# A change to a kernel

A Trainium2 kernel in raw Bass. Each change is traced through the code before it is run; then its result is given, and at the end why.

## The inputs

The reference program's inputs, by name, type and shape:

~~~text
x: float32 [32, 32, 256]
ctx_1024: float32 [32, 257, 256]
mask_1x1xSxS2_ik1: int32 [1, 1, 32, 257]
L0_xattn_wq: float32 [256, 256]
L0_xattn_bq: float32 [256]
L0_xattn_wk: float32 [256, 256]
L0_xattn_bk: float32 [256]
L0_xattn_wv: float32 [256, 256]
L0_xattn_bv: float32 [256]
L0_xattn_wo: float32 [256, 256]
L0_xattn_bo: float32 [256]
L0_attn_Wq: float32 [256, 256]
L0_attn_Wk: float32 [256, 256]
L0_attn_Wv: float32 [256, 256]
L0_attn_norm_w: float32 [8, 32]
L0_attn_Wo: float32 [256, 256]
L0_attn_bo: float32 [256]
L0_attn_diff_weight: float32 []
L0_ffn_router_w: float32 [8, 256]
L0_ffn_gate_w: float32 [8, 256, 512]
L0_ffn_gate_b: float32 [8, 512]
L0_ffn_up_w: float32 [8, 256, 512]
L0_ffn_up_b: float32 [8, 512]
L0_ffn_down_w: float32 [8, 512, 256]
L0_ffn_down_b: float32 [8, 256]
~~~

## The kernel

This version passes the check below. Parts that the changes do not touch are left out, as marked.

~~~python
from contextlib import ExitStack
import concourse.bass as bass
from concourse import mybir
ALU = mybir.AluOpType
ACT = mybir.ActivationFunctionType
AX = mybir.AxisListType
F32 = mybir.dt.float32
I32 = mybir.dt.int32
U32 = mybir.dt.uint32
P = 128
D = 256
DC = D // P
B = 32
S = 32
K = 257
KM = 256
KT = KM // P
H = 16
HD = D // H
GH = P // S
G = H // GH
HH = H // DC
T = B * S // P
BT = P // S
E = 8
F = 512
FT = F // P
TOK = B * S
TOPK = 2
# ... lines 30 to 37 stand in the diff
NCH = TOK // 512
MASKED = 10000.0
BIG = 3.0e38
# ... lines 41 to 47 stand in the diff
    def __call__(self, ins):
        self.n += 1
        ins.then_inc(self.sem, 1)
        self.eng.wait_ge(self.sem, self.base + self.n)
def tile_loop(eng, steps, per_tile, body):
# ... lines 53 to 63 stand in the diff
                      v_tail_d, expert_x, slots, out):
    with ExitStack() as ctx:
        def sb(name, shape, dt=F32):
            return ctx.enter_context(nc.sbuf_tensor(name, shape, dt))
        def sem(name):
            return ctx.enter_context(nc.semaphore(name))
        bank = [ctx.enter_context(nc.psum_tensor(f"bank{i}", [P, 512], F32)) for i in range(8)]
# ... lines 71 to 76 left out
        neg_half = sb("neg_half", [P, T])
# ... lines 78 to 80 left out
        sq, sk, sv, so = (sb(n, [P, DC, D]) for n in ("sq", "sk", "sv", "so"))
        wr = sb("wr", [P, DC, E])
        cols = sb("cols", [P, 4, DC])
# ... lines 84 to 87 left out
        one_m_dw = sb("one_m_dw", [P, 1])
# ... lines 89 to 93 left out
        mask_i = sb("mask_i", [P, K], I32)
        masked = sb("masked", [P, K])
# ... lines 96 to 122 left out
        at = [0]
        def piece(n):
            at[0] += n
            assert at[0] <= work.shape[1], at[0]
            return work[:, at[0] - n:at[0]]
        s_m = [piece(K) for g in range(G)]
# ... lines 129 to 141 stand in the diff
        q_flat = qT[:, :, :].rearrange("p c n -> p (c n)")
        bias_b = [q_flat[:, i * 2 * F:(i + 1) * 2 * F].rearrange("p (f n k) -> p n f k", f=FT, n=2)
# ... lines 144 to 156 left out
        o_sum = sb("o_sum", [P, DC, P])
        oT = sb("oT", [P, DC, P])
        x1 = sb("x1", [P, D])
        x1b = sb("x1b", [P, D])
        x1b_last = sb("x1b_last", [P, D])
        stats = sb("stats", [P, 6])
        mv = sb("mv", [P, 2])
        rstd = sb("rstd", [P, 1])
        xn1 = sb("xn1", [P, D])
        xn1T = sb("xn1T", [P, DC, P])
        qk1 = sb("qk1", [P, 2, DC, P])
# ... lines 168 to 176 left out
        o1T = sb("o1T", [P, DC, P])
        o1_sq = sb("o1_sq", [P, DC, P])
        ms = sb("ms", [P, 1])
        rms = sb("rms", [P, 1])
# ... lines 181 to 184 left out
        xn2 = sb("xn2", [P, D])
# ... lines 186 to 193 left out
        chosen_sum = sb("chosen_sum", [P, E])
# ... lines 195 to 204 left out
        before = sb("before", [P, P])
        ones_sq = sb("ones_sq", [P, P])
# ... lines 207 to 211 left out
        slot_f = sb("slot_f", [P, TOPK])
        slot_u = sb("slot_u", [P, TOPK], U32)
# ... lines 214 to 219 stand in the diff
        block_no = sb("block_no", [P, NB])
        count_i = sb("count_i", [P, E], I32)
# ... lines 222 to 227 left out
        whole = sb("whole", [P, E])
        early = sb("early", [P, E])
        done = sb("done", [P, E])
        base = sb("base", [P, E])
# ... lines 232 to 238 left out
        small_in, wq_in, wk_in, wv_in, wo_in, self_in, tail_in = (
            sem(n) for n in ("small_in", "wq_in", "wk_in", "wv_in", "wo_in", "self_in", "tail_in"))
        x_in = [sem(f"x_in{i}") for i in range(2)]
# ... lines 242 to 250 stand in the diff
        rows_in = [sem(f"rows_in{i}") for i in range(2)]
        bias_in = [sem(f"bias_in{i}") for i in range(2)]
        pool_steps, dve_steps, act_steps = sem("pool_steps"), sem("dve_steps"), sem("act_steps")
# ... lines 254 to 258 left out
        k_ps, k_evac, v_ps, v_evac, batch_ready = (
            sem(n) for n in ("k_ps", "k_evac", "v_ps", "v_evac", "batch_ready"))
        s_ps, s_masked, exp_done, inv_ready = (sem(n) for n in ("s_ps", "s_masked", "exp_done", "inv_ready"))
        bias_ps, bias_ready = sem("bias_ps"), sem("bias_ready")
        head_dims_ready = sem("head_dims_ready")
        pT_ps, pT0_evac, pT1_evac, o_ps, o_evac = (
            sem(n) for n in ("pT_ps", "pT0_evac", "pT1_evac", "o_ps", "o_evac"))
        spread_ready, spread_ps, oT_ready = (sem(n) for n in ("spread_ready", "spread_ps", "oT_ready"))
        y_ps, var1_ready, rstd1_ready, xn1_ready, x1T_ps, x1T_evac = (
            sem(n) for n in ("y_ps", "var1_ready", "rstd1_ready", "xn1_ready", "x1T_ps", "x1T_evac"))
        qk1_ps, qk1_evac, q1_bd_ready, v1_ps, v1_evac, s1_ps = (
            sem(n) for n in ("qk1_ps", "qk1_evac", "q1_bd_ready", "v1_ps", "v1_evac", "s1_ps"))
        s1_ready, exp1_done, attT_ready, o1_ps, o1_evac, y1_ps, ms_ready, rms_ready = (
            sem(n) for n in ("s1_ready", "exp1_done", "attT_ready", "o1_ps", "o1_evac", "y1_ps", "ms_ready", "rms_ready"))
        var2_ready, rstd2_ready, xn2_ready, x2T_ps, x2T_evac, lg_ps, lg_evac = (
            sem(n) for n in ("var2_ready", "rstd2_ready", "xn2_ready", "x2T_ps", "x2T_evac", "lg_ps", "lg_evac"))
        lg_centred, lg_exp, chosen_ready, gates_ready, rank_ps, gT_ready, slots_ready, seed_ps, y0_ready = (
            sem(n) for n in ("lg_centred", "lg_exp", "chosen_ready", "gates_ready", "rank_ps", "gT_ready",
                             "slots_ready", "seed_ps", "y0_ready"))
        q1_bd_half_ready = sem("q1_bd_half_ready")
        p1_fac_ready, att_ready = sem("p1_fac_ready"), sem("att_ready")
        zeros_ready, count_ps, table_ready = (sem(n) for n in ("zeros_ready", "count_ps", "table_ready"))
        xgT_ps, xgT_evac, gate_ps, gate_ready, up_ps, up_ready = (
            sem(n) for n in ("xgT_ps", "xgT_evac", "gate_ps", "gate_ready", "up_ps", "up_ready"))
# ... lines 283 to 285 left out
        def settle(eng):
            eng.nop(nofuse=True)
# ... lines 288 to 291 left out
        def _(sp):
# ... lines 293 to 322 left out
            def load_expert(e, part, signal):
                at_e = (E - 1 - e) * EW + part * DC * F
                src, n = ((gate_w, DC), (up_w, DC), (down_w, FT))[part]
                sp.dma_start(arena[:, bass.ds(at_e, DC * F)].rearrange("p (c f) -> p c f", c=n),
                             src.rearrange("e (c p) f -> p e c f", p=P)[:, bass.ds(e, 1), :, :].squeeze(1)
                             ).then_inc(signal, 16)
            def store_xn2(t, signal):
                sp.wait_ge(xn2_ready, t + 1)
                sp.dma_start(expert_x[bass.ds(t * P, P), :], xn2[:, :]).then_inc(signal, 16)
            def store_y0(t, signal):
                sp.wait_ge(y0_ready, t + 1)
                sp.dma_start(out[bass.ds(t * P, P), :], y0[:, :]).then_inc(signal, 16)
# ... lines 335 to 344 left out
            def load_ids(n):
                if n >= 3:
                    sp.wait_ge(xgT_ps, n - 2)
                row = sp.value_load(table[0:1, 2, n:n + 1], min_val=0, max_val=SLOTS - P)
                sp.dma_start(ids_i[:, n, :], slots[bass.ds(row, P), :]).then_inc(ids_in[n % 3], 16)
# ... lines 350 to 367 left out
            with sp.Fori(3, 7) as s:
                body(s)
                for part in range(3):
# ... lines 371 to 410 stand in the diff
        @block.gpsimd
        def _(pool):
# ... lines 413 to 452 left out
            def prepare_ahead(t, j):
                b = t * BT + j
                if not (isinstance(b, int) and b == 0):
                    pool.wait_ge(s_ps, 4 * b)
                prepare(b + BT - 1, (j - 1) % BT)
# ... lines 458 to 485 left out
            def close_att(t):
                pool.wait_ge(p1_fac_ready, t - 1)
                step(g.tensor_tensor(s1[:, :, :], s1[:, :, :],
                                     p1_fac[:, :].unsqueeze(2).to_broadcast([P, H, S]), ALU.mult))
                p1_v = s1[:, :, :].rearrange("p (h i) k -> p h i k", i=2)
# ... lines 491 to 499 stand in the diff
                step(g.tensor_scalar(rstd2[:, :], mv2[:, 1:2], LN_EPS, None, ALU.add))
                g.tensor_tensor(rstd2[:, :], rstd2[:, :], neg_half[:, 0:1], ALU.pow).then_inc(rstd2_ready, 1)
            def close_slots(t, signal):
                pool.wait_ge(slots_ready, t - 1)
# ... lines 504 to 529 left out
            def body(t, cross, attend, close):
# ... lines 531 to 534 left out
                if close:
# ... lines 536 to 542 stand in the diff
                if attend:
                    attend_rstd(t)
# ... lines 545 to 593 stand in the diff
        @block.tensor
        def _(pe):
            step = Steps(pe, None)
            mm = nc.tensor.matmul
            def first(t, n=0):
# ... lines 599 to 697 left out
            def weigh(t, j):
# ... lines 699 to 712 left out
                ins.then_inc(o_ps, 1)
# ... lines 714 to 727 stand in the diff
                if n in NSTAGE:
                    pe.wait_ge(table_ready, NSTAGE.index(n) + 2)
                return pe.value_load(table[0:1, 1, n:n + 1], min_val=0, max_val=(E - 1) * EW)
            def block_gate(n, w):
# ... lines 732 to 738 left out
            def block_up(n, w):
                if n >= 1:
                    pe.wait_ge(up_ready, n)
                for c in range(DC):
                    ins = mm(bank[1][:, :], xgT[:, c, :], arena[:, bass.ds(w + (DC + c) * F, F)],
                             start=(c == 0), stop=(c == DC - 1))
                ins.then_inc(up_ps, 1)
# ... lines 746 to 760 left out
            def close_weigh(t):
# ... lines 762 to 770 left out
                             attT_bd[:, h, :, :].rearrange("p b q -> p (b q)"), start=True, stop=True)
# ... lines 772 to 780 stand in the diff
            def turn_rows(to, rows, ready, count, done):
                pe.wait_ge(ready, count)
                for c in range(DC):
                    ins = nc.tensor.transpose(to[:, c * P:(c + 1) * P], rows[:, c * P:(c + 1) * P], ident[:, :])
                ins.then_inc(done, 1)
            def close_route(t):
                aside = place(t)
                pe.wait_ge(x2T_evac, t - 1)
                for c in range(DC):
                    ins = mm(aside[:, 0:E], xn2T[:, c, :], wr[:, c, :], start=(c == 0), stop=(c == DC - 1))
                ins.then_inc(lg_ps, 1)
# ... lines 792 to 800 left out
            def close_seed(t):
                aside = place(t)
                pe.wait_ge(gT_ready, t - 1)
                mm(aside[:, 0:D], gatesT[:, :], bd_r[:, :], start=True, stop=True).then_inc(seed_ps, 1)
# ... lines 805 to 818 left out
            def attend_qk(t):
                if first(t, 1):
                    pe.wait_ge(self_in, 16 * 8)
                pe.wait_ge(x1T_evac, t)
                for n, w in enumerate((sq, sk)):
                    for oc in range(DC):
                        for c in range(DC):
# ... lines 826 to 831 stand in the diff
                    ins = mm(misc[:, 0:D], xn1T[:, c, :], sv[:, c, :], start=(c == 0), stop=(c == DC - 1))
                ins.then_inc(v1_ps, 1)
            def attend_scores(t):
                pe.wait_ge(v1_evac, t)
# ... lines 836 to 841 stand in the diff
                                 q1_bd[:, c, b, :, :].rearrange("p h q -> p (h q)"), start=True, stop=True)
                ins.then_inc(s1_ps, 1)
            def body(t, cross, attend, close):
                for j in range(BT):
# ... lines 846 to 856 left out
                    if j == 1 and close:
# ... lines 858 to 863 stand in the diff
                        turn_rows(place(t), xn2, xn2_ready, t - 1, x2T_ps)
# ... lines 865 to 873 left out
                    if j == 2 and attend:
# ... lines 875 to 954 stand in the diff
        @block.scalar
        def _(act):
# ... lines 957 to 965 left out
# ... lines 966 to 976 stand in the diff
                a.copy(hT, bank[3][:, :].rearrange("p (f k) -> p f k", f=FT)).then_inc(hT_evac, 1)
            def halves_of(bk):
                return bk[:, 0:D].rearrange("p (c k) -> p c k", c=DC)
# ... lines 980 to 982 left out
            def close_lg_exp(t):
                act.wait_ge(lg_centred, t - 1)
                a.activation(lg_e[:, :], lg_c[:, :], ACT.Exp, accum_out=lg_sum[:, :]).then_inc(lg_exp, 1)
            def close_x2T(t, aside):
                act.wait_ge(x2T_ps, t - 1)
                a.copy(xn2T[:, :, :], halves_of(aside)).then_inc(x2T_evac, 1)
            def close_o1(t, aside):
                act.wait_ge(o1_ps, t - 1)
                a.copy(o1T[:, :, :], halves_of(aside)).then_inc(o1_evac, 1)
                a.activation(o1_sq[:, :, :], halves_of(aside), ACT.Square).then_inc(o1_evac, 1)
            def attend_x1T(t):
                act.wait_ge(x1T_ps, t)
                a.copy(xn1T[:, :, :], halves_of(bank[7])).then_inc(x1T_evac, 1)
            def attend_qk(t):
# ... lines 997 to 1002 stand in the diff
            def attend_exp(t):
                act.wait_ge(s1_ready, t)
                a.activation(s1[:, :, :], s1[:, :, :], ACT.Exp).then_inc(exp1_done, 1)
            def body(t, cross, attend, close):
                for j in range(BT):
# ... lines 1008 to 1023 left out
                    for g in range(G):
                        act.wait_ge(s_masked, 4 * b + g + 1)
                        if g == 0 and not (isinstance(b, int) and b < 2):
                            act.wait_ge(spread_ready, b - 1)
                        a.activation(p_exp[i][:, g, :], s_m[g][:, :], ACT.Exp, bias=s_min[:, g:g + 1], scale=-1.0,
                                     accum_out=p_sum[i][:, g:g + 1]).then_inc(exp_done, 1)
                        if g == 1 and j == 2 and close:
# ... lines 1031 to 1037 stand in the diff
                        if g == 3 and j == 2 and attend:
# ... lines 1039 to 1068 stand in the diff
                block_turned(n)
        @block.vector
        def _(dve):
# ... lines 1072 to 1130 left out
            def prepare_self():
# ... lines 1132 to 1135 left out
                dve.wait_ge(self_in, 16 * 8)
# ... lines 1137 to 1143 stand in the diff
                dve.wait_ge(s_ps, 4 * b + g + 1)
                if not (isinstance(b, int) and b == 0):
                    dve.wait_ge(exp_done, 4 * (b - 1) + g + 1)
# ... lines 1147 to 1150 left out
            def invert_sums(b, i):
                dve.wait_ge(exp_done, 4 * b)
# ... lines 1153 to 1166 stand in the diff
                settle(dve)
                w.bn_aggr(m[:, :], st[:, :]).then_inc(ready, 1)
            def make_table(first, after):
# ... lines 1170 to 1186 left out
                w.tensor_scalar(table[:, 1, first:after], b_expert[:, 0:blocks], float(-EW), float((E - 1) * EW),
# ... lines 1188 to 1203 stand in the diff
                    step(w.tensor_tensor(done[:, :], done[:, :], early[:, :], ALU.add))
            def block_gate(n):
                dve.wait_ge(gate_ps, n + 1)
# ... lines 1207 to 1217 stand in the diff
            def block_hidden(n):
                dve.wait_ge(up_ready, n + 1)
                dve.wait_ge(silu_done, n + 1)
                if n >= 1:
                    dve.wait_ge(hT_ps, n)
                w.tensor_tensor(h_rows, u_rows, silu, ALU.mult).then_inc(h_ready, 1)
            def block_weigh(n):
                dve.wait_ge(down_ps, n + 1)
                dve.wait_ge(ids_in[n % 3], 16 * (n // 3 + 1))
                if n >= 2:
                    dve.wait_ge(rows_added, 16 * (n - 1))
                w.tensor_scalar(y_rows[n % 2], bank[4][:, 0:D], ids[:, n, 1:2], None, ALU.mult).then_inc(y_ready, 1)
# ... lines 1230 to 1237 left out
            def close_turn(t):
                dve.wait_ge(att_ready, t - 1)
                for q in range(BT):
                    ins = w.transpose(attT_bd[32 * q:32 * q + 32, :, q, :], att[32 * q:32 * q + 32, :, :])
                ins.then_inc(attT_ready, 1)
            def close_ms(t, aside):
                dve.wait_ge(y1_ps, t - 1)
                w.tensor_scalar(ms[:, :], aside[:, D:D + 1], 1.0 / D, RMS_EPS, ALU.mult, ALU.add).then_inc(ms_ready, 1)
# ... lines 1246 to 1281 left out
            def close_rank(t, aside):
                dve.wait_ge(rank_ps, t - 1)
                step(w.tensor_tensor(pos[:, :], aside[:, 0:E], region[:, :], ALU.add))
                w.tensor_copy(gatesT[:, :], aside[0:E, P:2 * P]).then_inc(gT_ready, 1)
# ... lines 1286 to 1302 left out
            def close_y0(t, aside):
# ... lines 1304 to 1306 left out
                elif not (isinstance(t, int) and t <= 2):
                    dve.wait_ge(y0_stored, 16 * (t - 2))
                w.tensor_tensor(y0[:, :], aside[:, 0:D], x2[:, :], ALU.add).then_inc(y0_ready, 1)
            def attend_x1(t, x1b):
# ... lines 1311 to 1318 stand in the diff
                                ).then_inc(xn1_ready, 1)
            def attend_softmax(t):
# ... lines 1321 to 1326 left out
            def turn1(b):
                dve.wait_ge(pT_ps, 2 * b)
                w.tensor_copy(pT[1][:, :, :], bank[5][:, :].rearrange("p (k n) -> p k n", k=KT)).then_inc(pT1_evac, 1)
# ... lines 1330 to 1335 left out
            def body(t, cross, attend, close):
                aside = bank[1]
                for j in range(BT):
# ... lines 1339 to 1343 left out
                    if j == 0 and close:
# ... lines 1345 to 1350 stand in the diff
                    mask_scores(t, j, 1)
# ... lines 1352 to 1357 left out
                    if j == 3 and close:
# ... lines 1359 to 1450 stand in the diff
                block_hidden(n)
# ... lines 1452 to 1460 left out
    ins = {
        "x": a["x"].reshape(TOK, D),
        "ctxT": ctx.transpose(2, 0, 1),
        "ctx_tailT": ctx[:, KM, :].T,
        "mask": a["mask_1x1xSxS2_ik1"].reshape(S, K),
        "wqT": a["L0_xattn_wq"].T, "wkT": a["L0_xattn_wk"].T, "wvT": a["L0_xattn_wv"].T,
# ... lines 1467 to 1492 left out
~~~

## The check

Each version is built for the chip and then run in the instruction-level simulator with its race detector on. The run must end, and the outputs must be finite and agree with the reference within bounds. A version can fail by a data race, a semaphore race, a deadlock, NaN or inf, wrong values, a read of memory that it has not written, or a refusal by the build. The simulator fills memory that was never written with NaN and refuses most reads of bytes that still belong to an earlier tile.

## Change 1, to the kernel above

~~~diff
--- before.py
+++ after.py
@@ -30,8 +30,8 @@
 REGION = TOK
 NB = (TOK * TOPK + E * (P - 1)) // P
 TA = T - 2
-NSTAGE = [-(-(TOPK * P * t - E * (P - 1)) // P) for t in (TA, TA + 1)] + [NB]
-assert NSTAGE == [5, 7, 23]
+NSTAGE = [-(-(TOPK * P * t - E * (P - 1)) // P) for t in (TA - 1, TA, TA + 1)] + [NB]
+assert NSTAGE == [3, 5, 7, 23]
 SLOTS = (E - 1) * REGION + max(REGION, NB * P)
 EW = (2 * DC * F + FT * D)
 LATE = 1
@@ -41,7 +41,7 @@
 LN_EPS = 1e-5
 RMS_EPS = 1.1920928955078125e-07
 QSCALE = HD ** -0.5
-POOL_STEPS, DVE_STEPS = 4, 27
+POOL_STEPS, DVE_STEPS = 3, 27
 class Steps:
     def __init__(self, eng, sem):
         self.eng, self.sem, self.n, self.base = eng, sem, 0, 0
@@ -53,11 +53,14 @@
     body(0, True, False, False)
     body(1, True, True, False)
     before = steps.n
-    with eng.Fori(2, T) as t:
+    with eng.Fori(2, T - 1) as t:
         steps.base, steps.n = (t - 2) * per_tile + before, 0
         body(t, True, True, True)
         assert steps.n == per_tile, (steps.sem, steps.n)
-    steps.base, steps.n = 0, before + (T - 2) * per_tile
+    steps.base, steps.n = 0, before + (T - 3) * per_tile
+    body(T - 1, True, True, True)
+def is_last(t):
+    return isinstance(t, int) and t == T - 1
 def perceiver_program(nc, x, ctxT, ctx_tailT, mask, wqT, wkT, wvT, columns, woT, bo,
                       sqT, skT, svT, soT, sbo, diff_weight,
                       routerT, gate_w, gate_b, up_w, up_b, down_w, down_b, empty_slots,
@@ -129,13 +132,16 @@
         p_exp = [piece(G * K).rearrange("p (g k) -> p g k", g=G) for j in range(2)]
         pT = [piece(KT * 2 * P).rearrange("p (k n) -> p k n", k=KT) for c in range(DC)]
         at[0] = 0
-        xg = [piece(D) for _ in range(2)]
-        xgT = piece(D).rearrange("p (c k) -> p c k", c=DC)
-        y_rows = [piece(D) for _ in range(2)]
+        xg = [masked[:, 0:D], mask_i[:, 0:D].bitcast(F32)]
         g_rows = piece(F)
+        at[0] = 2 * K
+        h_rows = piece(F)
+        at[0] = G * K
         u_rows = piece(F)
         silu = piece(F)
-        h_rows = piece(F)
+        at[0] = 2 * G * K
+        y_rows = [piece(D) for _ in range(2)]
+        at[0] = 3 * G * K
         hT = piece(F).rearrange("p (f k) -> p f k", f=FT)
         x_all = sb("x_all", [P, T, D])
         qT = sb("qT", [P, DC, TOK + P])
@@ -214,6 +220,7 @@
         entry = sb("entry", [P, TOPK, 2])
         entry_i = entry[:, :, :].bitcast(I32)
         zeros = sb("zeros", [P, D])
+        xgT = zeros[:, :].rearrange("p (c k) -> p c k", c=DC)
         y0 = sb("y0", [P, D])
         up_to = sb("up_to", [P, E, E])
         block_i = sb("block_i", [P, NB], I32)
@@ -242,9 +249,11 @@
         cols_in, ones_ready = sem("cols_in"), sem("ones_ready")
         mask_in = sem("mask_in")
         ctx_in = [sem(f"ctx_in{j}") for j in range(BT)]
-        experts_in, late_in, empty_in, pads_in, xn2_stored, y0_stored, slots_stored, bias_stored, rows_added = (
-            sem(n) for n in ("experts_in", "late_in", "empty_in", "pads_in", "xn2_stored", "y0_stored",
+        experts_in, empty_in, pads_in, xn2_stored, y0_stored, slots_stored, bias_stored, rows_added = (
+            sem(n) for n in ("experts_in", "empty_in", "pads_in", "xn2_stored", "y0_stored",
                              "slots_stored", "bias_stored", "rows_added"))
+        late_in = [sem(f"late_in{i}") for i in range(3)]
+        k1_ps, k1_evac, count_taken = sem("k1_ps"), sem("k1_evac"), sem("count_taken")
         last_xn2_stored, last_y0_stored, last_slots_stored = (
             sem(n) for n in ("last_xn2_stored", "last_y0_stored", "last_slots_stored"))
         ids_in = [sem(f"ids_in{i}") for i in range(3)]
@@ -371,40 +380,43 @@
                     load_expert(s, part, experts_in)
             body(7)
             sp.wait_ge(v_ps, B - 2)
-            load_expert(E - 1, 0, late_in)
+            load_expert(E - 1, 0, late_in[0])
             store_xn2(TA - 1, xn2_stored)
-            sp.wait_ge(v_ps, B)
-            load_expert(E - 1, 1, late_in)
-            sp.wait_ge(s_ps, 4 * (B - 1))
-            load_expert(E - 1, 2, late_in)
-            store_y0(TA - 1, y0_stored)
             sp.wait_ge(bias_stored, 16 * BT)
-            sp.wait_ge(batch_ready, B + BT - 1)
-            sp.wait_ge(slots_stored, 16 * TOPK * TA)
+            sp.wait_ge(batch_ready, B)
+            sp.wait_ge(slots_stored, 16 * TOPK * (TA - 1))
             sp.wait_ge(table_ready, 1)
             load_ids(0)
             load_bias(0)
             load_ids(1)
             load_bias(1)
             load_ids(2)
-            store_xn2(TA, last_xn2_stored)
+            sp.wait_ge(v_ps, B)
+            load_expert(E - 1, 1, late_in[1])
+            sp.wait_ge(s_ps, 4 * (B - 1))
+            load_expert(E - 1, 2, late_in[2])
+            store_y0(TA - 1, y0_stored)
+            load_bias(2)
+            sp.wait_ge(slots_stored, 16 * TOPK * TA)
+            sp.wait_ge(table_ready, 2)
             load_ids(3)
-            load_bias(2)
             load_ids(4)
             load_bias(3)
+            store_xn2(TA, last_xn2_stored)
             load_bias(4)
-            store_xn2(TA + 1, last_xn2_stored)
             store_y0(TA, last_y0_stored)
             sp.wait_ge(last_slots_stored, 16 * TOPK)
-            sp.wait_ge(table_ready, 2)
-            for n in range(NSTAGE[0], NSTAGE[1]):
+            sp.wait_ge(table_ready, 3)
+            load_ids(5)
+            load_ids(6)
+            load_bias(5)
+            store_xn2(TA + 1, last_xn2_stored)
+            load_bias(6)
+            sp.wait_ge(last_slots_stored, 16 * TOPK * 2)
+            sp.wait_ge(table_ready, 4)
+            for n in range(NSTAGE[2], NB):
                 load_ids(n)
-                load_bias(n)
-            sp.wait_ge(last_slots_stored, 16 * TOPK * 2)
-            sp.wait_ge(table_ready, 3)
-            for n in range(NSTAGE[1], NB):
-                load_ids(n)
-                if n == NSTAGE[1]:
+                if n == NSTAGE[2]:
                     store_y0(TA + 1, last_y0_stored)
                 load_bias(n)
             sp.wait_ge(rows_added, 16 * NB)
@@ -491,9 +503,7 @@
                 g.tensor_tensor(att[:, :, :], p1_v[:, :, 0, :], p1_v[:, :, 1, :], ALU.add).then_inc(att_ready, 1)
             def close_rms(t):
                 pool.wait_ge(ms_ready, t - 1)
-                step(g.tensor_tensor(rms[:, :], ms[:, :], neg_half[:, 0:1], ALU.pow))
-                settle(pool)
-                g.tensor_scalar(rms[:, :], rms[:, :], one_m_dw[:, 0:1], None, ALU.mult).then_inc(rms_ready, 1)
+                g.tensor_tensor(rms[:, :], ms[:, :], neg_half[:, 0:1], ALU.pow).then_inc(rms_ready, 1)
             def close_rstd(t):
                 pool.wait_ge(var2_ready, t - 1)
                 settle(pool)
@@ -536,7 +546,8 @@
                     close_att(t)
                 if cross:
                     spread_batch(t, 0)
-                    prepare_ahead(t, 1)
+                    if not is_last(t):
+                        prepare_ahead(t, 1)
                 if close:
                     close_rms(t)
                     close_rstd(t)
@@ -545,49 +556,58 @@
                 if cross:
                     add_bias(t)
                     spread_batch(t, 1)
-                    prepare_ahead(t, 2)
+                    if not is_last(t):
+                        prepare_ahead(t, 2)
                 if attend:
                     attend_queries(t, DC)
+                if is_last(t):
+                    pool.wait_ge(pads_in, 32 * (1 + T - TA))
+                    pool.wait_ge(xn2_stored, 16 * (TA - 1))
+                    gather(0)
+                    gather(1)
                 if cross:
                     spread_batch(t, 2)
-                    prepare_ahead(t, 3)
-                if close:
+                    if not is_last(t):
+                        prepare_ahead(t, 3)
+                if close and not is_last(t):
                     close_slots(t, slots_stored)
             pool.wait_ge(empty_in, 16)
             tile_loop(pool, step, POOL_STEPS, body)
+            gather(2)
             spread_batch(T - 1, BT - 1)
             close_att(T)
-            pool.wait_ge(pads_in, 32 * (1 + T - TA))
-            pool.wait_ge(xn2_stored, 16 * TA)
+            close_slots(T - 1, slots_stored)
             attend_rstd(T)
             close_rms(T)
-            gather(0)
+            pool.wait_ge(xn2_stored, 16 * TA)
+            gather(3)
+            gather(4)
             close_rstd(T)
-            gather(1)
-            pool.wait_ge(y0_stored, 16 * TA)
+            pool.wait_ge(y0_stored, 16 * (TA - 1))
+            add(0)
             attend_queries(T, 1)
-            gather(2)
-            gather(3)
+            add(1)
             close_att(T + 1)
-            add(0)
             close_slots(T, last_slots_stored)
-            gather(4)
             close_rms(T + 1)
+            add(2)
             close_rstd(T + 1)
-            add(1)
             pool.wait_ge(last_xn2_stored, 16)
             gather(5)
             gather(6)
-            add(2)
-            close_slots(T + 1, last_slots_stored)
+            pool.wait_ge(y0_stored, 16 * TA)
             add(3)
             add(4)
+            close_slots(T + 1, last_slots_stored)
             pool.wait_ge(last_xn2_stored, 32)
             gather(7)
+            gather(8)
+            pool.wait_ge(last_y0_stored, 16)
+            add(5)
+            gather(9)
+            add(6)
             pool.wait_ge(last_y0_stored, 32)
-            add(5)
-            gather(8)
-            for n in range(6, NB):
+            for n in range(7, NB):
                 if n + 3 < NB:
                     gather(n + 3)
                 add(n)
@@ -714,14 +734,15 @@
             misc = bank[7]
             def place(t):
                 return {T: bank[2], T + 1: bank[7]}.get(t, bank[1]) if isinstance(t, int) else bank[1]
-            def count_choices(to):
-                mm(to[:, 0:E], ones_sq[:, :], chosen_sum[:, :], start=True, stop=True).then_inc(count_ps, 1)
+            def count_choices():
+                mm(bank[6][:, D:D + E], ones_sq[:, :], chosen_sum[:, :], start=True, stop=True).then_inc(count_ps, 1)
             def block_rows(n):
                 pe.wait_ge(rows_in[n % 2], 16 * (n // 2 + 1))
                 if n >= 1:
                     pe.wait_ge(xgT_evac, n)
+                to = bank[5] if n else bank[0]
                 for c in range(DC):
-                    ins = nc.tensor.transpose(bank[5][:, c * P:(c + 1) * P], xg[n % 2][:, c * P:(c + 1) * P],
+                    ins = nc.tensor.transpose(to[:, c * P:(c + 1) * P], xg[n % 2][:, c * P:(c + 1) * P],
                                               ident[:, :])
                 ins.then_inc(xgT_ps, 1)
             def block_weights(n):
@@ -772,9 +793,10 @@
                 ins.then_inc(o1_ps, 1)
             def close_project(t):
                 aside = place(t)
-                pe.wait_ge(o1_evac, 2 * (t - 1))
+                pe.wait_ge(o1_evac, 2 * t - 3)
                 for c in range(DC):
                     mm(aside[:, 0:D], o1T[:, c, :], so[:, c, :], start=(c == 0), stop=(c == DC - 1))
+                pe.wait_ge(o1_evac, 2 * (t - 1))
                 for c in range(DC):
                     ins = mm(aside[:, D:D + 1], o1_sq[:, c, :], ones_col[:, :], start=(c == 0), stop=(c == DC - 1))
                 ins.then_inc(y1_ps, 1)
@@ -826,6 +848,13 @@
                             ins = mm(misc[:, (n * DC + oc) * P:(n * DC + oc + 1) * P],
                                      w[:, c, oc * P:(oc + 1) * P], xn1T[:, c, :], start=(c == 0), stop=(c == DC - 1))
                 ins.then_inc(qk1_ps, 1)
+            def attend_half(to, w, done):
+                pe.wait_ge(x1T_evac, T)
+                for oc in range(DC):
+                    for c in range(DC):
+                        ins = mm(to[:, oc * P:(oc + 1) * P], w[:, c, oc * P:(oc + 1) * P], xn1T[:, c, :],
+                                 start=(c == 0), stop=(c == DC - 1))
+                ins.then_inc(done, 1)
             def attend_v(t):
                 pe.wait_ge(qk1_evac, t)
                 for c in range(DC):
@@ -836,6 +865,7 @@
                 pe.wait_ge(q1_bd_ready, t)
                 if isinstance(t, int) and t == T:
                     pe.wait_ge(q1_bd_half_ready, 1)
+                    pe.wait_ge(k1_evac, 1)
                 for c in range(DC):
                     for b in range(BT):
                         ins = mm(misc[32 * b:32 * b + 32, c * 256:(c + 1) * 256], qk1[:, 1, c, b * S:(b + 1) * S],
@@ -858,6 +888,9 @@
                         close_project(t)
                     if j == 3 and close:
                         close_rank(t)
+                    if j == 3 and is_last(t):
+                        pe.wait_ge(k_evac, B)
+                        block_rows(0)
                     if j == 2 and attend:
                         turn_rows(misc, xn1, xn1_ready, t, x1T_ps)
                     if j == 2 and close:
@@ -875,80 +908,97 @@
                         attend_v(t)
                     if j == 0 and attend:
                         attend_spread(t)
+                    if j == 0 and is_last(t):
+                        pe.wait_ge(slots_ready, TA - 1)
+                        pe.wait_ge(o_evac, t * BT - 1)
+                        count_choices()
                     if has_prev:
                         weigh(pt, pj)
                     if j == 0 and close:
                         close_weigh(t)
-                    if j == 3 and close:
+                    if j == 3 and close and not is_last(t):
                         close_seed(t)
             tile_loop(pe, step, 0, body)
-            pe.wait_ge(slots_ready, TA)
-            pe.wait_ge(k_evac, B)
-            count_choices(bank[0])
             turn(T - 1, BT - 1, 0)
+            pe.wait_ge(table_ready, 1)
+            w = block_weights(0)
+            pe.wait_ge(experts_in, 48 * (E - LATE))
+            pe.wait_ge(late_in[0], 16)
+            block_gate(0, w)
+            close_seed(T - 1)
             turn(T - 1, BT - 1, 1)
+            pe.wait_ge(late_in[1], 16)
+            pe.wait_ge(y0_ready, TA)
+            block_up(0, w)
             weigh(T - 1, BT - 1)
             attend_spread(T)
+            pe.wait_ge(pT1_evac, B)
+            block_rows(1)
+            w_last, w = w, block_weights(1)
+            block_turn(0)
+            block_gate(1, w)
+            pe.wait_ge(slots_ready, TA)
+            pe.wait_ge(o_evac, B)
+            count_choices()
+            block_rows(2)
             attend_project(T)
             close_weigh(T)
+            block_up(1, w)
             close_project(T)
+            pe.wait_ge(late_in[2], 16)
+            block_down(0, w_last)
+            w_last, w = w, block_weights(2)
+            block_gate(2, w)
             turn_rows(misc, xn1, xn1_ready, T, x1T_ps)
-            attend_qk(T)
+            block_up(2, w)
+            attend_half(misc, sq, qk1_ps)
+            block_turn(1)
+            pe.wait_ge(count_taken, 2)
+            attend_half(bank[6], sk, k1_ps)
+            turn_rows(place(T), xn2, xn2_ready, T - 1, x2T_ps)
             attend_v(T)
-            pe.wait_ge(table_ready, 1)
-            w = block_weights(0)
-            turn_rows(place(T), xn2, xn2_ready, T - 1, x2T_ps)
-            block_rows(0)
-            pe.wait_ge(experts_in, 48 * (E - LATE))
-            pe.wait_ge(late_in, 48 * LATE)
-            block_gate(0, w)
+            block_rows(3)
             close_route(T)
-            block_up(0, w)
-            block_rows(1)
-            block_turn(0)
+            block_down(1, w_last)
             attend_scores(T)
+            w_last, w = w, block_weights(3)
+            block_rows(4)
+            block_gate(3, w)
+            block_turn(2)
+            block_up(3, w)
             close_rank(T)
-            w_last, w = w, block_weights(1)
-            block_gate(1, w)
-            block_up(1, w)
-            block_down(0, w_last)
-            block_rows(2)
-            block_turn(1)
+            block_down(2, w_last)
             close_seed(T)
-            pe.wait_ge(slots_ready, T - 1)
-            count_choices(bank[6])
-            w_last, w = w, block_weights(2)
-            close_weigh(T + 1)
-            block_gate(2, w)
-            close_project(T + 1)
-            block_up(2, w)
-            block_down(1, w_last)
-            block_rows(3)
-            block_turn(2)
-            w_last, w = w, block_weights(3)
-            turn_rows(place(T + 1), xn2, xn2_ready, T, x2T_ps)
-            block_gate(3, w)
-            close_route(T + 1)
-            block_up(3, w)
-            block_down(2, w_last)
-            block_rows(4)
-            block_turn(3)
             w_last, w = w, block_weights(4)
             block_gate(4, w)
+            pe.wait_ge(slots_ready, T - 1)
+            count_choices()
+            block_up(4, w)
+            close_weigh(T + 1)
+            close_project(T + 1)
+            block_turn(3)
+            block_down(3, w_last)
+            turn_rows(place(T + 1), xn2, xn2_ready, T, x2T_ps)
+            block_rows(5)
+            close_route(T + 1)
+            block_turn(4)
+            block_down(4, w)
+            w = block_weights(5)
             close_rank(T + 1)
-            block_up(4, w)
-            block_down(3, w_last)
+            block_gate(5, w)
+            pe.wait_ge(slots_ready, T)
+            count_choices()
+            block_up(5, w)
             close_seed(T + 1)
-            pe.wait_ge(slots_ready, T)
-            count_choices(bank[6])
-            block_rows(5)
-            block_turn(4)
-            for n in range(5, NB):
-                w_last, w = w, block_weights(n)
+            w_last, w = w, block_weights(6)
+            block_rows(6)
+            block_turn(5)
+            for n in range(6, NB):
                 block_gate(n, w)
                 block_up(n, w)
                 block_down(n - 1, w_last)
                 if n + 1 < NB:
+                    w_last, w = w, block_weights(n + 1)
                     block_rows(n + 1)
                 block_turn(n)
             block_down(NB - 1, w)
@@ -966,11 +1016,16 @@
             act.wait_ge(tails_evac, 1)
             def block_rows(n):
                 act.wait_ge(xgT_ps, n + 1)
-                a.copy(xgT, bank[5][:, 0:D].rearrange("p (c k) -> p c k", c=DC)).then_inc(xgT_evac, 1)
+                if n == 0:
+                    act.wait_ge(pads_in, 32 * (1 + T - TA))
+                a.copy(xgT, (bank[5] if n else bank[0])[:, 0:D].rearrange("p (c k) -> p c k", c=DC)
+                       ).then_inc(xgT_evac, 1)
             def block_silu(n):
                 act.wait_ge(gate_ready, n + 1)
                 if n >= 1:
                     act.wait_ge(h_ready, n)
+                else:
+                    act.wait_ge(spread_ready, B - 1)
                 a.activation(silu, g_rows, ACT.Silu).then_inc(silu_done, 1)
             def block_turned(n):
                 act.wait_ge(hT_ps, n + 1)
@@ -997,6 +1052,10 @@
                 act.wait_ge(qk1_ps, t)
                 a.activation(qk1[:, :, :, :], bank[7][:, :].rearrange("p (n c k) -> p n c k", n=2, c=DC),
                              ACT.Copy, scale=QSCALE ** 0.5).then_inc(qk1_evac, 1)
+            def attend_half(n, ready, signal):
+                act.wait_ge(ready, T if n == 0 else 1)
+                a.activation(qk1[:, n, :, :], halves_of(bank[6] if n else bank[7]), ACT.Copy, scale=QSCALE ** 0.5
+                             ).then_inc(signal, 1)
             def attend_v(t):
                 act.wait_ge(v1_ps, t)
                 a.copy(v1[:, :], bank[7][:, 0:D]).then_inc(v1_evac, 1)
@@ -1031,7 +1090,9 @@
                             close_x2T(t, bank[1])
                         if g == 1 and j == 2 and attend:
                             attend_qk(t)
-                        if g == 3 and j == 3 and attend:
+                        if g == 1 and j == 3 and is_last(t):
+                            block_rows(0)
+                        if g == 3 and j == 3 and attend and not is_last(t):
                             attend_exp(t)
                         if g == 1 and j == 0 and close:
                             close_o1(t, bank[1])
@@ -1039,30 +1100,39 @@
                             attend_v(t)
             tile_loop(act, Steps(act, act_steps), 0, body)
             turn0(B)
-            close_o1(T, bank[2])
-            attend_x1T(T)
-            attend_qk(T)
-            attend_v(T)
-            close_x2T(T, bank[2])
-            block_rows(0)
+            act.wait_ge(pT_ps, 2 * B)
+            a.copy(pT[1][:, :, :], bank[5][:, :].rearrange("p (k n) -> p k n", k=KT)).then_inc(pT1_evac, 1)
+            attend_exp(T - 1)
             block_silu(0)
-            close_lg_exp(T)
             block_rows(1)
             block_turned(0)
-            attend_exp(T)
+            close_o1(T, bank[2])
             block_silu(1)
             block_rows(2)
+            attend_x1T(T)
+            attend_half(0, qk1_ps, qk1_evac)
             block_turned(1)
-            close_o1(T + 1, bank[7])
+            attend_half(1, k1_ps, k1_evac)
+            close_x2T(T, bank[2])
+            attend_v(T)
             block_silu(2)
             block_rows(3)
+            close_lg_exp(T)
             block_turned(2)
-            close_x2T(T + 1, bank[7])
+            attend_exp(T)
             block_silu(3)
             block_rows(4)
+            close_o1(T + 1, bank[7])
             block_turned(3)
+            block_silu(4)
+            close_x2T(T + 1, bank[7])
+            block_rows(5)
+            block_turned(4)
             close_lg_exp(T + 1)
-            for n in range(4, NB):
+            block_silu(5)
+            block_rows(6)
+            block_turned(5)
+            for n in range(6, NB):
                 block_silu(n)
                 if n + 1 < NB:
                     block_rows(n + 1)
@@ -1137,7 +1207,8 @@
                 w.transpose(biasT[:, 0, :], bg_c[:, :, :].rearrange("p e f -> p (e f)"))
                 w.transpose(biasT[:, 1, :], bu_c[:, :, :].rearrange("p e f -> p (e f)")).then_inc(bias_turned, 1)
                 for c in range(DC):
-                    ins = w.tensor_scalar(so[:, c, :], so[:, c, :], cols[:, 3, c:c + 1], None, ALU.mult)
+                    ins = w.tensor_scalar(so[:, c, :], so[:, c, :], cols[:, 3, c:c + 1], one_m_dw[:, 0:1],
+                                          ALU.mult, ALU.mult)
                 step(ins)
             def mask_scores(t, j, g):
                 b = t * BT + j
@@ -1153,14 +1224,17 @@
                 if not (isinstance(b, int) and b <= 2):
                     dve.wait_ge(spread_ready, b - 2)
                 w.reciprocal(p_inv[i][:, :], p_sum[i][:, :]).then_inc(inv_ready, 1)
-            def finish_weighing(t):
+            def spread_halves():
+                return bank[7][:, :].rearrange("p (c n k) -> p c n k", c=DC, n=2)
+            def weigh_tail(t):
                 dve.wait_ge(spread_ps, t)
-                both = bank[7][:, :].rearrange("p (c n k) -> p c n k", c=DC, n=2)
                 tail = v_tail[:, :, bass.ds((t - 1) * BT, BT)].unsqueeze(3).to_broadcast([P, DC, BT, S])
                 step(w.tensor_tensor(o_sum[:, :, :].rearrange("p c (b q) -> p c b q", b=BT),
-                                     both[:, :, 1, :].rearrange("p c (b q) -> p c b q", b=BT), tail, ALU.mult))
+                                     spread_halves()[:, :, 1, :].rearrange("p c (b q) -> p c b q", b=BT), tail, ALU.mult))
+            def finish_weighing(t):
+                dve.wait_ge(o_evac, t * BT)
                 step(w.tensor_tensor(o_sum[:, :, :], o_sum[:, :, :], o_raw[:, :, :], ALU.add))
-                w.tensor_tensor(oT[:, :, :], o_sum[:, :, :], both[:, :, 0, :], ALU.mult).then_inc(oT_ready, 1)
+                w.tensor_tensor(oT[:, :, :], o_sum[:, :, :], spread_halves()[:, :, 0, :], ALU.mult).then_inc(oT_ready, 1)
             def norm_stats(x_ap, st, m, ready):
                 settle(dve)
                 step(w.bn_stats(st[:, :], x_ap))
@@ -1188,16 +1262,20 @@
                                 ALU.mult, ALU.add)
                 w.tensor_scalar(table[:, 2, first:after], b_first[:, 0:blocks], float(P), None, ALU.mult
                                 ).then_inc(table_ready, 1)
-            def stage_table(s):
-                first, after = (0, *NSTAGE)[s:s + 2]
+            def read_count(s):
                 whole = s < len(NSTAGE) - 1
                 dve.wait_ge(count_ps, s + 1)
-                step(w.tensor_scalar(count_i[:, :], bank[6 if s else 0][:, 0:E], float(0 if whole else P - 1), None, ALU.add))
+                w.tensor_scalar(count_i[:, :], bank[6][:, D:D + E], float(0 if whole else P - 1), None, ALU.add
+                                ).then_inc(count_taken, 1)
+            def count_blocks(s):
+                dve.wait_ge(count_taken, s + 1)
                 step(w.tensor_scalar(nblocks_i[:, :], count_i[:, :], P.bit_length() - 1, None, ALU.logical_shift_right))
                 step(w.tensor_copy(nblocks[:, :], nblocks_i[:, :]))
                 step(w.tensor_tensor(nblocks[:, :], nblocks[:, :], done[:, :], ALU.subtract))
+            def stage_table(s):
+                first, after = (0, *NSTAGE)[s:s + 2]
                 make_table(first, after)
-                if whole:
+                if s < len(NSTAGE) - 1:
                     step(w.tensor_tensor(early[:, :], nblocks[:, :], ends[:, :], ALU.subtract))
                     step(w.tensor_scalar(early[:, :], early[:, :], float(after - first), 0.0, ALU.add, ALU.max))
                     step(w.tensor_tensor(early[:, :], early[:, :], nblocks[:, :], ALU.min))
@@ -1207,11 +1285,15 @@
                 dve.wait_ge(bias_in[n % 2], 16 * (n // 2 + 1))
                 if n >= 1:
                     dve.wait_ge(silu_done, n)
+                else:
+                    dve.wait_ge(exp_done, 4 * (B - 1) + 2)
                 w.tensor_tensor(g_rows.rearrange("p (f k) -> p f k", f=FT),
                                 bank[0][:, :].rearrange("p (f k) -> p f k", f=FT), bias_b[n % 2][:, 0, :, :], ALU.add
                                 ).then_inc(gate_ready, 1)
             def block_up(n):
                 dve.wait_ge(up_ps, n + 1)
+                if n == 0:
+                    dve.wait_ge(spread_ready, B - 1)
                 w.tensor_tensor(u_rows.rearrange("p (f k) -> p f k", f=FT),
                                 bank[1][:, :].rearrange("p (f k) -> p f k", f=FT), bias_b[n % 2][:, 1, :, :], ALU.add
                                 ).then_inc(up_ready, 1)
@@ -1311,8 +1393,8 @@
                 dve.wait_ge(y_ps, t)
                 dve.wait_ge(xb_ready, t)
                 step(w.tensor_tensor(x1[:, :], bank[7][:, 0:D], x_all[:, bass.ds(t - 1, 1), :].squeeze(1), ALU.add))
+                norm_stats(x1[:, :], stats, mv, var1_ready)
                 w.tensor_tensor(x1b[:, :], x1[:, :], sbo_s[:, :], ALU.add)
-                norm_stats(x1[:, :], stats, mv, var1_ready)
             def attend_xn1(t):
                 dve.wait_ge(rstd1_ready, t)
                 w.tensor_scalar(xn1[:, :], x1[:, :], mv[:, 0:1], rstd[:, 0:1], ALU.subtract, ALU.mult
@@ -1345,6 +1427,8 @@
                         close_sums(t)
                     if j == 3 and close:
                         close_gates(t)
+                    if j == 1 and is_last(t):
+                        count_blocks(0)
                     if j == 1 and isinstance(t, int) and t == 0:
                         prepare_self()
                     mask_scores(t, j, 0)
@@ -1359,92 +1443,104 @@
                         close_rank(t, aside)
                     mask_scores(t, j, 2)
                     mask_scores(t, j, 3)
-                    if j == 3 and close:
+                    if j == 3 and close and not is_last(t):
                         close_slots(t)
                     if j == 1 and close:
                         close_x2(t, aside, x1b)
                     if j == 1 and attend:
                         attend_x1(t, x1b)
-                    if j == 3 and close:
+                    if j == 3 and close and not is_last(t):
                         close_y0(t, aside)
                     if j == 3 and attend:
                         attend_softmax(t)
                     if j == 2 and close:
                         close_lg(t, aside)
+                    if j == 0 and is_last(t):
+                        dve.wait_ge(o_ps, b)
+                        read_count(0)
                     if has_prev:
                         pick_heads(b, pj)
                     if j == 0 and attend:
-                        dve.wait_ge(o_evac, t * BT)
+                        weigh_tail(t)
                         finish_weighing(t)
                     if j == 1 and attend:
                         attend_xn1(t)
                     if j == 1 and close:
                         close_xn2(t)
+                    if j == 1 and is_last(t):
+                        stage_table(0)
                     if j == 2 and close:
                         close_top(t)
             tile_loop(dve, step, DVE_STEPS, body)
             invert_sums(B, 1)
-            turn1(B)
+            close_y0(T - 1, bank[1])
             close_sums(T)
+            block_gate(0)
+            close_slots(T - 1)
+            block_up(0)
             pick_heads(B, BT - 1)
-            dve.wait_ge(o_evac, B)
+            block_hidden(0)
+            weigh_tail(T)
+            close_turn(T)
             finish_weighing(T)
-            close_turn(T)
+            read_count(1)
+            count_blocks(1)
+            block_gate(1)
+            stage_table(1)
             attend_x1(T, x1b_last)
-            stage_table(0)
+            block_up(1)
+            close_ms(T, bank[2])
             attend_xn1(T)
-            close_ms(T, bank[2])
+            block_hidden(1)
+            block_weigh(0)
             close_x2(T, bank[2], x1b)
+            block_gate(2)
+            close_xn2(T)
+            block_up(2)
+            block_hidden(2)
             dve.wait_ge(qk1_evac, T)
             w.tensor_tensor(
                 q1_bd[:, 1, :, :, :],
                 qk1[:, 0, 1, :].rearrange("p (b q) -> p b q", b=BT).unsqueeze(2).to_broadcast([P, BT, HH, S]),
                 head_mask[:, :].unsqueeze(1).unsqueeze(3).to_broadcast([P, BT, HH, S]), ALU.mult
                 ).then_inc(q1_bd_half_ready, 1)
-            close_xn2(T)
-            block_gate(0)
             close_lg(T, bank[2])
             close_top(T)
-            block_up(0)
-            block_hidden(0)
+            block_weigh(1)
+            attend_softmax(T)
             close_gates(T)
-            attend_softmax(T)
-            block_gate(1)
+            block_gate(3)
             close_sums(T + 1)
-            block_up(1)
-            block_hidden(1)
+            close_rank(T, bank[2])
+            block_up(3)
+            close_slots(T)
+            close_y0(T, bank[2])
             close_turn(T + 1)
-            block_weigh(0)
-            close_rank(T, bank[2])
-            close_slots(T)
-            block_gate(2)
-            close_y0(T, bank[2])
+            read_count(2)
+            count_blocks(2)
+            stage_table(2)
             close_ms(T + 1, bank[7])
+            block_weigh(2)
+            block_hidden(3)
             close_x2(T + 1, bank[7], x1b_last)
-            block_up(2)
-            block_hidden(2)
-            block_weigh(1)
+            block_gate(4)
+            block_up(4)
             close_xn2(T + 1)
-            stage_table(1)
-            block_gate(3)
-            block_up(3)
-            block_hidden(3)
+            block_hidden(4)
+            block_weigh(3)
             close_lg(T + 1, bank[7])
             close_top(T + 1)
             close_gates(T + 1)
-            block_weigh(2)
-            block_gate(4)
+            block_weigh(4)
             close_rank(T + 1, bank[7])
             close_slots(T + 1)
-            block_up(4)
-            block_hidden(4)
-            block_weigh(3)
-            stage_table(2)
             block_gate(5)
+            read_count(3)
+            count_blocks(3)
+            stage_table(3)
+            block_up(5)
             close_y0(T + 1, bank[7])
-            block_up(5)
             block_hidden(5)
-            block_weigh(4)
             for n in range(6, NB):
                 block_gate(n)
                 block_up(n)
~~~

### Trace

1. Inventory, in diff order.
 - NSTAGE becomes [3, 5, 7, 23].
 - POOL_STEPS goes from 4 to 3.
 - `tile_loop` peels t = T-1 = 7.
 - `xg` moves to `masked` and `mask_i`. `xgT` moves to `zeros`. `g_rows`, `h_rows`, `u_rows`, `silu`, `y_rows` and `hT` get new offsets in `work`.
 - `late_in` becomes three semaphores; `k1_ps`, `k1_evac` and `count_taken` are new.
 - SP loads, stores and expert parts are reordered.
 - Pool: `close_rms` loses a multiply, last-tile prepares are dropped, and gathers 0 and 1 move into the last tile.
 - PE: counts go to bank[6][:, D:D+E], block 0's rows to bank[0], q and k of tile T are split, and the tail is reordered.
 - ACT: the tail is reordered, and the last pT[1] copy moves there.
 - DVE: `so` is scaled by `one_m_dw`, `weigh_tail` is split off, counting is split, and the tail is reordered.

2. Step counters. The loop runs t = 2..6, five trips, and then `before + (T - 3) * per_tile` adds five tiles. The peeled body continues from there. Pool loses one `step` in `close_rms`, so 4 becomes 3. DVE keeps both sum steps, one now in `weigh_tail`. With T = 8 and TA = 6, the stage limits are (1280-1016)/128 → 3, (1536-1016)/128 → 5 and (1792-1016)/128 → 7. These agree with the assert.

3. `rms` loses the factor `one_m_dw`. `so` gains it through `one_m_dw[:, 0:1], ALU.mult, ALU.mult`, two fp32 [P,1] scalars of one dtype, which is legal for VectorE. `ms` comes from `o1_sq`, not from `so`, so the product is unchanged.

4. Work offsets.
 - s_m fills 0..1028, p_exp[0] 1028..2056, p_exp[1] 2056..3084, and pT[0] starts at 3084.
 - g_rows 0..512 lies over s_m[0] and s_m[1], and `exp_done, 4 * (B - 1) + 2` covers both.
 - h_rows 514..1026 lies over s_m[2] and s_m[3]. `invert_sums(B, 1)` waits exp_done 128 earlier on DVE.
 - u_rows and silu, 1028..2052, lie over p_exp[0], last used by batch 30. Both first writers wait `spread_ready, B - 1` = 31.
 - hT is written after hT_ps 1, whose `block_turn(0)` follows `weigh(T - 1, BT - 1)` on PE.

5. First count. PE waits o_evac 27, counts into bank[6], then weighs batch 27 and raises o_ps to 28. DVE waits `o_ps, b` = 28 before `read_count(0)`, so the two engines are apart in bank 6. The next weigh needs an eviction that DVE makes after that read. That use is ordered, provided the weigh's own wait, which is not printed, is the usual o_evac one.

6. Can the peeled tile deadlock? PE's `block_rows(0)` at j = 3 needs gather(0), which needs ids 0, which need table_ready 1. DVE gives that at j = 1 of tile 7. SP's batch_ready 32 comes from the prepare of batch 31 at j = 0. In the tail, `close_y0(T - 1)` raises y0_ready to 6 = TA, which `block_up(0)` waits for, and its seed was issued earlier by `close_seed(T - 1)`. No cycle appears.

7. Is `masked` still read when gather(0) lands in it? The gather follows `spread_batch(t, 1)`, when scores of batches 30 and 31 may still be unmasked. The body of `mask_scores` and `gather` are left out, so this stays an open risk.

8. `xgT` is a single buffer. Is the ACT copy of block n+1 kept behind PE's last read for block n? On ACT, `block_rows(n)` has only `act.wait_ge(xgT_ps, n + 1)` (plus pads_in at n = 0). The protection therefore rests on PE order: transpose n+1 must come after `block_up(n)`, which reads `xgT[:, c, :]`. For n = 0, `block_up(0, w)` precedes `block_rows(1)`, and the order holds.

9. For n = 1 the new PE order is `block_rows(1)`, `block_turn(0)`, `block_gate(1, w)`, `count_choices()`, `block_rows(2)`, `attend_project(T)`, `close_weigh(T)`, `block_up(1, w)`. So xgT_ps reaches 3 before `block_up(1)` is issued, and that matmul still has to read block 1 from xgT.

10. Could other ACT waits order it? Before `block_rows(2)`, ACT runs `close_o1(T)` (o1_ps, raised by `close_weigh(T)`, before `block_up(1)`) and `block_silu(1)`. The latter waits gate_ready 2, from DVE's `block_gate(1)`, and h_ready 1, from `block_hidden(0)`. DVE reaches `block_up(1)` later than both. None of these follows PE's up matmul for block 1. The copy into xgT and the matmul's read of xgT are thus unordered. Engines run in parallel and synchronize only through semaphores, as the Trainium skill's architecture page states.

11. The same again at n = 3: PE issues `block_rows(4)`, then `block_gate(3, w)`, `block_turn(2)`, `block_up(3, w)`. ACT's `block_rows(4)` follows `block_silu(3)`, which needs gate_ready 4 and h_ready 3, neither of which covers `block_up(3)`. At n = 2, `block_up(2, w)` precedes `block_rows(3)`, and at n = 4 and 5 the up also precedes the next rows.

12. The bank[6] k half closes: `count_taken, 2` comes before its matmul, and `attend_scores` waits `k1_evac, 1` before the later counts.

13. Weighing: the printed lines give a certain lack of order on xgT at block 1, between ACT's copy of block 2 and PE's `block_up(1)`. The race detector should report it whichever side wins. The possible overwrite of `masked` would be a race met earlier, of the same kind. Wrong values would be only a consequence. The forecast is a data race.

Verdict before the run: it fails with a data race (chance of passing: 5 in 100).

### Result

The version failed with a data race.

~~~text
RaceCondition: Single-core race (core 0)
WRITE(zeros) without proper synchronization with prior op READ(zeros) which is PE instruction #1657, but this WRITE is only synchronized with PE instructions through #1656.
Prior Instruction I-2897 :  PE Matmult out=[dt.float32@bank1_set:[[512, 128], [1, 512]]] in=[dt.float32@arena_set:R[PE_tmp_2895][[24576, 128], [1, 512]], dt.float32@zeros_set:[[256, 128], [1, 128]]] start_tensor_calc=True stop_tensor_calc=False tile_size=(128, 128) tile_position=(0, 0) 
Current Instruction I-5120 : ACT TensorCopy wait:S[xgT_ps]>=3 out=[dt.float32@zeros_set:[[256, 128], [1, 256]]] in=[dt.float32@bank5_set:[[512, 128], [1, 256]]]  update:S[xgT_evac]++1
~~~

## Trying a fix

Steps 9 and 10 found it: ACT I-5120, the copy of block 2 into `zeros`, waits only `xgT_ps` 3, and ACT is synchronized with PE only through #1656; #1657, I-2897, is the first matmul of `block_up(1, w)`. A wait in ACT's `block_rows` also mends step 11's block 3.

~~~diff
--- before.py
+++ after.py
@@ -1019,4 +1019,6 @@
                 if n == 0:
                     act.wait_ge(pads_in, 32 * (1 + T - TA))
+                else:
+                    act.wait_ge(up_ps, n)
                 a.copy(xgT, (bank[5] if n else bank[0])[:, 0:D].rearrange("p (c k) -> p c k", c=DC)
                        ).then_inc(xgT_evac, 1)
~~~

`up_ps` n follows the last read of block n - 1 from `xgT`. Before `block_up(1)` and `block_up(3)`, PE needs nothing that ACT supplies after the waiting copy, so no deadlock is expected. No step count changes. Gather 0 had run before the reported copy, so a race of it with earlier reads of `masked` would likely have shown. The main risk is a hidden fault further along the reordered tail. Chance of passing: 77 in 100.

The patched version failed with a data race.

~~~text
PsumBankConflict: PSUM bank conflict (core 0): PE WRITE(bank2) and the earlier Activation READ(bank2) both use PSUM bank 2, partitions 0-31, and nothing orders them: the earlier instruction is Activation instruction #356 and engine PE is only synchronized with Activation instructions through #355. Two engines may not access one 2048-byte PSUM bank within the same 32-partition quadrant at the same time, reads included and whether or not their bytes overlap (here partitions 0-127 on Activation and 0-127 on PE): the bank is one single-ported RAM per partition and the hardware does not arbitrate. On trn2 the NEFF runs to completion and NRT reports TRAINIUM_NC_ERROR_TYPE_PSUM_COLLISION (NRT_EXEC_COMPLETED_WITH_ERR, code 1004), a colliding read can return corrupted data and a colliding Activation or DVE write is mostly dropped; measured for every pairing of a PE write, an Activation read or write and a DVE read or write in one block, clean across quadrants and across banks. Order the two with a semaphore wait, or put them on different banks. (neuron-cc's scheduler fences such pairs, in a p
~~~

### A second try, on top of the first

The first fault is gone: its message does not return and another race now shows. The message, cut at its end, puts ACT's read #356 of bank 2 against a PE write synchronized only through ACT #355. `close_o1(T, bank[2])` reads bank 2 twice, the copy for `o1T` and then the Square for `o1_sq`, each raising `o1_evac`. The change let `close_project` write `aside[:, 0:D]` after `o1_evac, 2 * t - 3`, 13 at T = 8: only the copy. The full count, 14, is awaited after those matmuls. So #355 is likely the copy and #356 the Square. Different bytes do not help: the bank is shared. The full wait must precede the first matmul, as before the change. The function's other calls, bank 1 in the loop and bank 7 at T + 1, share the mend.

~~~diff
--- before.py
+++ after.py
@@ -794,8 +794,7 @@
             def close_project(t):
                 aside = place(t)
-                pe.wait_ge(o1_evac, 2 * t - 3)
+                pe.wait_ge(o1_evac, 2 * (t - 1))
                 for c in range(DC):
                     mm(aside[:, 0:D], o1T[:, c, :], so[:, c, :], start=(c == 0), stop=(c == DC - 1))
-                pe.wait_ge(o1_evac, 2 * (t - 1))
                 for c in range(DC):
                     ins = mm(aside[:, D:D + 1], o1_sq[:, c, :], ones_col[:, :], start=(c == 0), stop=(c == DC - 1))
~~~

With the full count awaited first, both ACT reads of the bank end before either projection product is written. ACT issues the Square straight after the copy with no wait between, so the larger count adds no cycle. No step or semaphore total changes. What remains is a third fault later in the tail, in lines that the run had not reached; the printed handovers of banks 5, 6 and 7 look ordered. Chance of passing: 74 in 100.

The patched version passed the check.

The run confirms both patches together, on the simulator and not on a chip. The first alone removed its message and did not pass; the second was not run alone. They cure both races. Given up is the change's start of the `so` products before the Square ends. The second try's "Different bytes do not help" misleads: `halves_of(aside)` reads columns 0 to D, the bytes that `aside[:, 0:D]` overwrites. Who reads #355 and #356 was inferred.

## Why change 1 failed

The deciding rule is the one on the Trainium skill's architecture page: engines run in parallel and are ordered only by semaphores. Before the change, the tail issued `block_up(n)` ahead of `block_rows(n + 1)`, so `xgT_ps` covered the read of `xgT`.

For the second fault the rule is the PSUM page's: PE's write and ACT's read may not meet in one bank and quadrant. Before the change, `close_project` awaited both of ACT's reads before its first matmul; the count 2t - 3 covers one.

A chip can be harmed by either (not run): `block_up(1, w)` may read block 2's data from `xgT`, and the other pair may end in a PSUM collision.

The trace in hindsight. Steps 8 to 11 decided the first fault, and step 11's second site, `block_rows(4)` before `block_up(3, w)`, is covered by the same new wait.

The trace missed the `close_project` split, which step 1 does not list. In the printed tail nothing else makes `close_project(T)` wait for the Square. In the loop the pair occurs from t = 2, but PE's waits ahead of `close_project` are left out there, so whether they order it is not shown. The patched version awaits the full count at each call.

Step 7's doubt about `masked` rested on left-out lines; the passing run leaves those lines unchanged and raised no race there in the simulator. Step 5 also leaned on an unprinted wait.

To carry over. When a tail is reordered around a single buffer, check for each refill that a wait ahead of it covers the last reader, whether that reader raises the semaphore itself or something ordered after it does; a wait on the refill's own producer is enough only where the producer is so ordered. When one wait is split to start a write earlier, check that every reader of the old data is still ordered before the write and, in PSUM, that every access by another engine to the same bank and quadrant is ordered against it, whichever bytes it touches.
